# Rescheduling batch 1's norm, turn and attention work one step later, and reordering the high/low matmul passes in attention and the up projections

A Trainium2 kernel in raw Bass, reviewed for correctness before it was run.

## The reference

~~~python
import numpy as np
import jax
import jax.numpy as jnp
def _softmax(x, axis=-1):
    return jax.nn.softmax(x, axis=axis)
def _gelu(x):
    return jax.nn.gelu(x, approximate=True)
def _silu(x):
    return jax.nn.silu(x)
def _sigmoid(x):
    return jax.nn.sigmoid(x)
def _layernorm(x, axis=-1, eps=1e-05):
    m = jnp.mean(x, axis=axis, keepdims=True)
    v = jnp.var(x, axis=axis, keepdims=True)
    return (x - m) / jnp.sqrt(v + eps)
def _scatter_add(tgt, idx, src, axis=0):
    return tgt.at[idx].add(src)
def _segment_sum(src, seg, n):
    return jax.ops.segment_sum(src, seg, n)
kernel_name = 'mk_adaln_d1_jaxref_r8_2db6c0'
def setup_inputs(seed: int=0):
    np.random.seed(seed)
    _w = jnp.asarray
    def _L0_attn_setup():
        import jax, jax.numpy as jnp
        import numpy as np
        BH = 32
        BW = 32
        key = jax.random.key(seed)
        k1, k2, k3, k4 = jax.random.split(key, 4)
        B, S, K, N = (2, 256, 512, 512)
        data = jax.random.normal(k1, (B, S, K), dtype=jnp.float32)
        weight = jax.random.normal(k2, (N, K), dtype=jnp.float32) * 0.02
        bias = jax.random.normal(k3, (N,), dtype=jnp.float32) * 0.02
        Nb, Kb = (N // BH, K // BW)
        block_on = jax.random.uniform(k4, (Nb, Kb)) < 0.3
        mask = jnp.repeat(jnp.repeat(block_on, BH, axis=0), BW, axis=1).astype(jnp.int32)
        return {'data': data, 'mask': mask, 'weight': weight, 'bias': bias}
    _L0_attn_in = _L0_attn_setup()
    def _L0_ffn_setup():
        import jax, jax.numpy as jnp
        import numpy as np
        DIM = 512
        HID = 1376
        R = 16
        SCALING = 32.0 / 16.0
        def _lora_linear(x, w, a, b):
            base = jnp.einsum('bsd,od->bso', x, w)
            low = jnp.einsum('bsr,or->bso', jnp.einsum('bsd,rd->bsr', x, a), b)
            return base + low * SCALING
        key = jax.random.key(seed)
        ks = jax.random.split(key, 10)
        s_in = 1.0 / np.sqrt(DIM)
        s_hid = 1.0 / np.sqrt(HID)
        return {'x': jax.random.normal(ks[0], (4, 256, DIM), jnp.float32), 'w1': jax.random.normal(ks[1], (HID, DIM), jnp.float32) * s_in, 'w3': jax.random.normal(ks[2], (HID, DIM), jnp.float32) * s_in, 'w2': jax.random.normal(ks[3], (DIM, HID), jnp.float32) * s_hid, 'lora_A1': jax.random.normal(ks[4], (R, DIM), jnp.float32) * s_in, 'lora_B1': jax.random.normal(ks[5], (HID, R), jnp.float32) * 0.02, 'lora_A3': jax.random.normal(ks[6], (R, DIM), jnp.float32) * s_in, 'lora_B3': jax.random.normal(ks[7], (HID, R), jnp.float32) * 0.02, 'lora_A2': jax.random.normal(ks[8], (R, HID), jnp.float32) * s_hid, 'lora_B2': jax.random.normal(ks[9], (DIM, R), jnp.float32) * 0.02}
    _L0_ffn_in = _L0_ffn_setup()
    _L0_c = _w((lambda *s: np.random.randn(*s).astype(np.float32) * 0.05)(2, 512))
    _L0_wmod = _w((lambda *s: np.random.randn(*s).astype(np.float32) * 0.05)(512, 6 * 512) * 512 ** (-0.5))
    _d = {'L0_attn_data': _L0_attn_in['data'], 'L0_attn_mask': _L0_attn_in['mask'], 'L0_attn_weight': _L0_attn_in['weight'], 'L0_attn_bias': _L0_attn_in['bias'], 'L0_ffn_w1': _L0_ffn_in['w1'], 'L0_ffn_w3': _L0_ffn_in['w3'], 'L0_ffn_w2': _L0_ffn_in['w2'], 'L0_ffn_lora_A1': _L0_ffn_in['lora_A1'], 'L0_ffn_lora_B1': _L0_ffn_in['lora_B1'], 'L0_ffn_lora_A3': _L0_ffn_in['lora_A3'], 'L0_ffn_lora_B3': _L0_ffn_in['lora_B3'], 'L0_ffn_lora_A2': _L0_ffn_in['lora_A2'], 'L0_ffn_lora_B2': _L0_ffn_in['lora_B2'], 'L0_c': _L0_c, 'L0_wmod': _L0_wmod}
    _x0 = _d['L0_attn_data']
    _d['L0_attn_data'] = jax.random.normal(jax.random.fold_in(jax.random.key(seed), 1), (2, 512, 512), dtype=_x0.dtype)
    del _x0
    return _d
def reference(L0_attn_data, L0_attn_mask, L0_attn_weight, L0_attn_bias, L0_ffn_w1, L0_ffn_w3, L0_ffn_w2, L0_ffn_lora_A1, L0_ffn_lora_B1, L0_ffn_lora_A3, L0_ffn_lora_B3, L0_ffn_lora_A2, L0_ffn_lora_B2, L0_c, L0_wmod):
    def _L0_attn_ref(data, mask, weight, bias):
        import jax, jax.numpy as jnp
        import numpy as np
        BH = 32
        BW = 32
        N, K = weight.shape
        Nb, Kb = (N // BH, K // BW)
        bm = mask.reshape(Nb, BH, Kb, BW).sum(axis=(1, 3)) > 0
        wb = weight.reshape(Nb, BH, Kb, BW) * bm[:, None, :, None].astype(weight.dtype)
        w = wb.reshape(N, K)
        out = jnp.einsum('bsk,nk->bsn', data, w) + bias
        return out
    def _L0_ffn_ref(x, w1, w3, w2, lora_A1, lora_B1, lora_A3, lora_B3, lora_A2, lora_B2):
        import jax, jax.numpy as jnp
        import numpy as np
        DIM = 512
        HID = 1376
        R = 16
        SCALING = 32.0 / 16.0
        def _lora_linear(x, w, a, b):
            base = jnp.einsum('bsd,od->bso', x, w)
            low = jnp.einsum('bsr,or->bso', jnp.einsum('bsd,rd->bsr', x, a), b)
            return base + low * SCALING
        h1 = _lora_linear(x, w1, lora_A1, lora_B1)
        h3 = _lora_linear(x, w3, lora_A3, lora_B3)
        g = jax.nn.silu(h1) * h3
        return _lora_linear(g, w2, lora_A2, lora_B2)
    x = L0_attn_data
    mod = (_silu(L0_c) @ L0_wmod).reshape(L0_c.shape[0], 6, 1, -1)
    sa, ca, ga, sb, cb, gb = (mod[:, 0], mod[:, 1], mod[:, 2], mod[:, 3], mod[:, 4], mod[:, 5])
    ga = (2 * (ga >= 0) - 1) * jnp.maximum(jnp.abs(ga), 0.25)
    gb = (2 * (gb >= 0) - 1) * jnp.maximum(jnp.abs(gb), 0.25)
    h = _layernorm(x, axis=-1) * (1 + ca) + sa
    x = x + ga * _L0_attn_ref(h, L0_attn_mask, L0_attn_weight, L0_attn_bias)
    h = _layernorm(x, axis=-1) * (1 + cb) + sb
    x = x + gb * _L0_ffn_ref(h, L0_ffn_w1, L0_ffn_w3, L0_ffn_w2, L0_ffn_lora_A1, L0_ffn_lora_B1, L0_ffn_lora_A3, L0_ffn_lora_B3, L0_ffn_lora_A2, L0_ffn_lora_B2)
    return x
_drawn_inputs = setup_inputs
def setup_inputs(seed=0):
    import zlib
    import numpy as np
    out = dict(_drawn_inputs(seed))
    spreads = {}
    factors = {'L0_attn_bias': 8.0}
    for name, (base, spread) in spreads.items():
        noise = np.random.default_rng([zlib.crc32(name.encode()), seed]).standard_normal(out[name].shape)
        drawn = base * np.exp(spread * noise) if base else spread * noise
        out[name] = jnp.asarray(drawn.astype(out[name].dtype))
    for name, factor in factors.items():
        out[name] = (out[name] * factor).astype(out[name].dtype)
    return out
~~~

## The kernel before

This version passed the check below.

~~~python
from contextlib import ExitStack
import numpy as np
import concourse.bass as bass
from concourse import mybir
P = 128
ALU = mybir.AluOpType
ACT = mybir.ActivationFunctionType
AX = mybir.AxisListType
F32 = mybir.dt.float32
F32R = mybir.dt.float32r
I32 = mybir.dt.int32
B, S, D, HID, R = 2, 512, 512, 1376, 16
BLOCK = 32
SCALING = 32.0 / 16.0
EPS = 1e-05
GATE_MIN = 0.25
KT = D // P
T = S // P
TILES = B * T
NORMS = 2 * TILES
HT = -(-HID // P)
WIDTH = [min(P, HID - j * P) for j in range(HT)]
NB = D // BLOCK
SLOTS = 5
WORK = 4
EARLY_TILES = 2
RANKS = 4 * R
SHIFT_A, SCALE_A, GATE_A, SHIFT_F, SCALE_F, GATE_F = range(6)
QUAD = 32
BOTH = 0
MOD_PASSES = [[(SHIFT_A, BOTH), (SCALE_A, BOTH)],
              [(GATE_A, 1), (GATE_A, 2)],
              [(SHIFT_F, BOTH), (SCALE_F, BOTH), (GATE_F, 1), (GATE_F, 2)]]
A2_COLS = -(-HT // 2) * P
LORA_B2, LORA_B13, LORA_A13, LORA_A2 = 0, D, D + HID, D + HID + D
LORA_COLS = LORA_A2 + A2_COLS
LORA_EARLY = 2
LORA_CUTS = [(LORA_B2, LORA_B13 + P), (LORA_A13, LORA_A2 + P), (LORA_B13 + P, LORA_A13), (LORA_A2 + P, LORA_COLS)]
BLOCK_ONES, KEEP_B, KEEP_A, KEEP_BIAS = 0, P, P + 1, P + 2
CONST_COLS = P + 3
MERGES = [("merge", r) for r in range(3 * HT)]
STEP_TURNS = {0: (8,), 1: (9,), 2: (10,), 3: (11,), 5: (12,), 6: (13,), 7: (14,), 8: (15,)}
STEP_ATTN = {1: 4, 2: 5, 3: 6, 4: 7}
STEP_MOMENTS = {0: (9, 10), 1: (11, 12), 2: (13,), 3: (14,), 4: (15,)}
STEP_GATES_READ = 7
MAKER = {"h": {5: "dve", 7: "dve"}, "high": {1: "pool"},
         "low": {2: "dve", 3: "dve", 6: "dve", 7: "dve"}}
POOL_ADDS = {"x1": (0, 1, 2), "x2": (T, T + 2)}
def side_jobs():
    jobs = [("mod", 0), ("mask", 0), ("cols", 0), ("mod", 1), ("cols", 1), *MERGES[0:3]]
    for s in range(HT):
        jobs += MERGES[3 * (s + 1):3 * (s + 2)]
        jobs += [("norm", n) for n in STEP_TURNS.get(s, ())]
        if s in STEP_ATTN:
            jobs.append(("attn", STEP_ATTN[s]))
    return jobs
SIDE_JOBS = side_jobs()
SIDE = {job: n for n, job in enumerate(SIDE_JOBS)}
def build(nc, x, mask, weight, bias, ffn, lora, c, wmod, identity, consts, out):
    x_rows = x.rearrange("(b p t) d -> b p t d", b=B, p=P)
    out_rows = out.rearrange("b (p t) d -> b p t d", p=P)
    wmod_rows = wmod.rearrange("(k p) n -> p k n", p=P)
    with ExitStack() as ctx:
        def sb(name, shape, dt=F32, at=ctx):
            return at.enter_context(nc.sbuf_tensor(name, shape, dt))
        def sem(name):
            return ctx.enter_context(nc.semaphore(name))
        xt = sb("xt", [P, B, T, D])
        ht_hi = [sb(f"ht_hi{b}", [P, KT, S], F32R) for b in range(B)]
        ht_lo = [sb(f"ht_lo{b}", [P, KT, S], F32R) for b in range(B)]
        work = sb("work", [P, WORK, D])
        raw = sb("raw", [P, SLOTS, D])
        g = sb("g", [P, S])
        g_hi = [sb(f"g_hi{n}", [P, S], F32R) for n in range(2)]
        g_lo = [sb(f"g_lo{n}", [P, S], F32R) for n in range(2)]
        gate_row = sb("gate_row", [P, B, D])
        parts = sb("parts", [P, LORA_COLS], F32R)
        shift = sb("shift", [P, 2, KT, B])
        one_plus = sb("one_plus", [P, 2, KT, B])
        stats = sb("stats", [P, 2, 6])
        moments = sb("moments", [P, NORMS, 2])
        var_eps = sb("var_eps", [P, NORMS])
        rstd = sb("rstd", [P, NORMS])
        minus_half = sb("minus_half", [P, 1])
        def weight_tiles(js, at):
            for j in js:
                for n in range(2):
                    up_hi[n].append(sb(f"w{n}_hi{j}", [P, KT, WIDTH[j]], F32R, at))
                    up_lo[n].append(sb(f"w{n}_lo{j}", [P, KT, WIDTH[j]], F32R, at))
                down_hi.append(sb(f"w2_hi{j}", [P, D], F32R, at))
                down_lo.append(sb(f"w2_lo{j}", [P, D], F32R, at))
        up_hi, up_lo, down_hi, down_lo = [[], []], [[], []], [], []
        weight_tiles(range(EARLY_TILES), ctx)
        with ExitStack() as early:
            mask_sb = sb("mask_sb", [P, KT, D], I32, at=early)
            wa = sb("wa", [P, KT, D], at=early)
            wmod_sb = sb("wmod_sb", [P, KT, 6 * D], at=early)
            lora_raw = sb("lora_raw", [P, LORA_COLS], at=early)
            const = sb("const", [P, CONST_COLS], at=early)
            mask_part = sb("mask_part", [P, KT * NB], at=early)
            block_on = sb("block_on", [P, KT * NB], at=early)
            ct = sb("ct", [P, KT, B], at=early)
            silu_c = sb("silu_c", [P, KT, 1 + B, QUAD], at=early)
            mod_rows = sb("mod_rows", [2 * QUAD, D], at=early)
            bias_raw = sb("bias_raw", [2, D], at=early)
            wa_hi = [sb(f"wa_hi{k}", [P, D], F32R, at=early) for k in range(KT)]
            wa_lo = [sb(f"wa_lo{k}", [P, D], F32R, at=early) for k in range(KT)]
            gates = sb("gates", [P, D], at=early)
            ident = sb("ident", [P, P], at=early)
            bias_parts = sb("bias_parts", [2, D], F32R, at=early)
            ones = sb("ones", [2, P], F32R, at=early)
        weight_tiles(range(EARLY_TILES, HT), ctx)
        acc = [ctx.enter_context(nc.psum_tensor(f"acc{t}", [P, D], F32)) for t in range(T)]
        up_a = ctx.enter_context(nc.psum_tensor("up_a", [P, S], F32))
        up_b = ctx.enter_context(nc.psum_tensor("up_b", [P, S], F32))
        side = [ctx.enter_context(nc.psum_tensor(f"side{n}", [P, 512], F32)) for n in range(2)]
        c_loaded = sem("c_loaded")
        const_loaded = sem("const_loaded")
        ident_loaded = sem("ident_loaded")
        bias_loaded = sem("bias_loaded")
        mask_loaded = sem("mask_loaded")
        lora_loaded = [sem(f"lora_loaded{n}") for n in range(len(LORA_CUTS))]
        silu_c_ready = sem("silu_c_ready")
        bias_high_ready = sem("bias_high_ready")
        bias_ready = sem("bias_ready")
        ones_ready = sem("ones_ready")
        parts_high_ready = sem("parts_high_ready")
        parts_kept = sem("parts_kept")
        parts_ready = sem("parts_ready")
        mask_summed = sem("mask_summed")
        mask_out = sem("mask_out")
        block_on_ready = sem("block_on_ready")
        wa_masked = sem("wa_masked")
        wa_high_ready = sem("wa_high_ready")
        wa_ready = sem("wa_ready")
        mod_out = sem("mod_out")
        gates_ready = sem("gates_ready")
        cols_ready = sem("cols_ready")
        cols_out = sem("cols_out")
        gate_abs_ready = sem("gate_abs_ready")
        mod_rows_ready = sem("mod_rows_ready")
        silu_c_cleared = sem("silu_c_cleared")
        gate_sign_ready = sem("gate_sign_ready")
        gate_row_ready = sem("gate_row_ready")
        stats_ready = sem("stats_ready")
        moments_ready = sem("moments_ready")
        exponent_ready = sem("exponent_ready")
        variance_ready = sem("variance_ready")
        rstd_ready = sem("rstd_ready")
        normed = sem("normed")
        turned = sem("turned")
        made = {(what, maker): sem(f"{what}_ready_{maker}" if maker else f"{what}_ready")
                for what in MAKER for maker in ["", *sorted(set(MAKER[what].values()))]}
        attn_out = sem("attn_out")
        attn_gated = sem("attn_gated")
        merge_out = sem("merge_out")
        merged = sem("merged")
        w_high_ready = sem("w_high_ready")
        w_ready = sem("w_ready")
        h1_out = sem("h1_out")
        silu_ready = sem("silu_ready")
        h3_out = sem("h3_out")
        g_ready = sem("g_ready")
        g_high_ready = sem("g_high_ready")
        g_low_ready = sem("g_low_ready")
        down_out = sem("down_out")
        down_gated = sem("down_gated")
        rows_added = {(x, maker): sem(f"{x}_ready_{maker}") for x in POOL_ADDS for maker in ("pool", "dve")}
        stored = sem("stored")
        x_loaded = [sem(f"x_loaded{b}") for b in range(B)]
        wmod_a_loaded = [sem(f"wmod_a_loaded{k}") for k in range(KT)]
        wmod_gate_loaded = sem("wmod_gate_loaded")
        wmod_f_loaded = [sem(f"wmod_f_loaded{k}") for k in range(KT)]
        wa_loaded = [sem(f"wa_loaded{k}") for k in range(KT)]
        raw_loaded = [sem(f"raw_loaded{n}") for n in range(SLOTS)]
        side_read = {"mask": block_on_ready, "cols": cols_ready, "attn": attn_gated,
                     "merge": merged}
        def f32(ap):
            return ap.bitcast(F32)
        def weight_parts(r):
            j, n = divmod(r, 3)
            if n < 2:
                src = raw[:, r % SLOTS, 0:KT * WIDTH[j]].rearrange("p (k n) -> p k n", k=KT)
                return src, up_hi[n][j][:], up_lo[n][j][:]
            return raw[0:WIDTH[j], r % SLOTS], down_hi[j][0:WIDTH[j]], down_lo[j][0:WIDTH[j]]
        def tile_of(n):
            return n // TILES, n % T, n // T % 2
        def done(what, n):
            makers = MAKER[what]
            maker = makers.get(n, "")
            return made[what, maker], sum(makers.get(m, "") == maker for m in range(n + 1))
        def added(x, n):
            by_pool = sum(m in POOL_ADDS[x] for m in range(n + 1))
            if n in POOL_ADDS[x]:
                return rows_added[x, "pool"], by_pool
            return rows_added[x, "dve"], n + 1 - by_pool
        def mod_bank(n):
            return up_b if n == 2 else side[SIDE[("mod", n)] % 2]
        block = ctx.enter_context(nc.Block())
        @block.sync
        def _(sp):
            sp.dma_start(xt[:, 0], x_rows[0]).then_inc(x_loaded[0], 16)
            sp.dma_start(mask_sb[:], mask).then_inc(mask_loaded, 16)
            for k in range(KT):
                sp.dma_start(wmod_sb[:, k, 0:GATE_A * D], wmod_rows[:, k, 0:GATE_A * D]).then_inc(wmod_a_loaded[k], 16)
            gate_cols = slice(GATE_A * D, SHIFT_F * D)
            sp.dma_start(wmod_sb[:, :, gate_cols], wmod_rows[:, :, gate_cols]).then_inc(wmod_gate_loaded, 16)
            for k in range(KT):
                sp.dma_start(wa[:, k], weight[:, k]).then_inc(wa_loaded[k], 16)
            def load_lora(n):
                lo, hi = LORA_CUTS[n]
                sp.dma_start(lora_raw[:, lo:hi], lora[:, lo:hi]).then_inc(lora_loaded[n], 16)
            for n in range(LORA_EARLY):
                load_lora(n)
            for k in range(KT):
                sp.dma_start(wmod_sb[:, k, SHIFT_F * D:], wmod_rows[:, k, SHIFT_F * D:]).then_inc(wmod_f_loaded[k], 16)
            for r in range(3 * HT):
                if r == 3:
                    for n in range(LORA_EARLY, len(LORA_CUTS)):
                        load_lora(n)
                elif r == 5:
                    sp.dma_start(xt[:, 1], x_rows[1]).then_inc(x_loaded[1], 16)
                if r >= SLOTS:
                    sp.wait_ge(w_ready, r - SLOTS + 1)
                sp.dma_start(raw[:, r % SLOTS], ffn[r]).then_inc(raw_loaded[r % SLOTS], 16)
            for n in range(TILES):
                sp.wait_ge(*added("x2", n))
                sp.dma_start(out_rows[n // T, :, n % T], xt[:, n // T, n % T]).then_inc(stored, 16)
            sp.wait_ge(stored, 16 * TILES)
        @block.gpsimd
        def _(pool):
            nc.gpsimd.memset(silu_c[:], 0.0).then_inc(silu_c_cleared, 1)
            nc.gpsimd.memset(minus_half[:], -0.5).then_inc(exponent_ready, 1)
            pool.wait_ge(exponent_ready, 1)
            def root(i):
                pool.wait_ge(moments_ready, i + 1)
                nc.gpsimd.tensor_scalar(var_eps[:, i:i + 1], moments[:, i, 1:2], EPS, None,
                                        ALU.add).then_inc(variance_ready, 1)
                pool.wait_ge(variance_ready, i + 1)
                nc.gpsimd.tensor_tensor(rstd[:, i:i + 1], var_eps[:, i:i + 1], minus_half[:],
                                        ALU.pow).then_inc(rstd_ready, 1)
            def high(n):
                b, t, _ = tile_of(n)
                pool.wait_ge(*done("h", n))
                nc.gpsimd.tensor_copy(ht_hi[b][:, :, t * P:(t + 1) * P],
                                      work[:, n % WORK].rearrange("p (k s) -> p k s", k=KT)
                                      ).then_inc(made["high", "pool"], 1)
            def low(n):
                b, t, _ = tile_of(n)
                pool.wait_ge(*done("high", n))
                nc.gpsimd.tensor_tensor(
                    ht_lo[b][:, :, t * P:(t + 1) * P], work[:, n % WORK].rearrange("p (k s) -> p k s", k=KT),
                    f32(ht_hi[b][:, :, t * P:(t + 1) * P]), ALU.subtract).then_inc(made["low", ""], 1)
            def gate_rows(n, roots, lows):
                pool.wait_ge(gates_ready, n // B + 1)
                pool.wait_ge(rstd_ready, roots)
                pool.wait_ge(made["low", ""], lows)
                if n >= B:
                    pool.wait_ge(attn_gated, T * (n - B + 1))
                nc.gpsimd.partition_broadcast(gate_row[:, n % B], gates[n * QUAD:n * QUAD + 1]
                                              ).then_inc(gate_row_ready, 1)
                pool.wait_ge(gate_row_ready, n + 1)
            def add_rows(x, n, gated):
                b, t = divmod(n, T)
                pool.wait_ge(gated, n + 1)
                nc.gpsimd.tensor_tensor(xt[:, b, t], work[:, t], xt[:, b, t], ALU.add
                                        ).then_inc(rows_added[x, "pool"], 1)
            for i in range(T):
                root(i)
            low(0)
            high(1)
            low(1)
            gate_rows(0, 4, 2)
            add_rows("x1", 0, attn_gated)
            add_rows("x1", 1, attn_gated)
            root(4)
            root(5)
            add_rows("x1", 2, attn_gated)
            root(6)
            root(7)
            gate_rows(1, 8, 2)
            low(4)
            low(5)
            gate_rows(2, 8, 4)
            root(8)
            root(9)
            low(8)
            root(10)
            low(9)
            root(11)
            root(12)
            low(10)
            root(13)
            low(11)
            root(14)
            root(15)
            gate_rows(3, NORMS, 8)
            for i in range(12, NORMS):
                low(i)
            for n in POOL_ADDS["x2"]:
                add_rows("x2", n, down_gated)
        @block.scalar
        def _(act):
            act.dma_start(ident[:], identity).then_inc(ident_loaded, 16)
            act.dma_start(ct[:], c).then_inc(c_loaded, 16)
            act.dma_start(const[:], consts).then_inc(const_loaded, 16)
            act.dma_start(bias_raw[:], bias).then_inc(bias_loaded, 16)
            act.wait_ge(c_loaded, 16)
            act.wait_ge(silu_c_cleared, 1)
            nc.scalar.activation(silu_c[:, :, BOTH, 0:B], ct[:], ACT.Silu).then_inc(silu_c_ready, 1)
            nc.scalar.activation(silu_c[:, :, 1:1 + B, 0], ct[:], ACT.Silu).then_inc(silu_c_ready, 1)
            act.wait_ge(bias_loaded, 16)
            nc.scalar.activation(bias_parts[:], bias_raw[:], ACT.Copy).then_inc(bias_high_ready, 1)
            def modulation(n):
                act.wait_ge(mod_out, 2 * n + 1)
                if n:
                    act.wait_ge(cols_out, n)
                nc.scalar.activation(mod_rows[:], mod_bank(2 * n)[0:2 * QUAD], ACT.Copy
                                     ).then_inc(mod_rows_ready, 1)
            def modulate(i):
                b, t, second = tile_of(i)
                act.wait_ge(turned, i + 1)
                act.wait_ge(cols_ready, second + 1)
                src = side[SIDE[("norm", i)] % 2] if i >= TILES else acc[i % T]
                for k in range(KT):
                    last = nc.scalar.activation(
                        work[:, i % WORK, k * P:(k + 1) * P], src[:, k * P:(k + 1) * P], ACT.Identity,
                        bias=shift[:, second, k, b:b + 1], scale=one_plus[:, second, k, b:b + 1])
                last.then_inc(made["h", ""], 1)
            def high(i):
                b, t, second = tile_of(i)
                act.wait_ge(*done("h", i))
                if second:
                    act.wait_ge(attn_out, T * (b + 1))
                nc.scalar.activation(ht_hi[b][:, :, t * P:(t + 1) * P],
                                     work[:, i % WORK].rearrange("p (k s) -> p k s", k=KT),
                                     ACT.Copy).then_inc(made["high", ""], 1)
            def weight_high(r):
                act.wait_ge(merged, r + 1)
                src, dst, _ = weight_parts(r)
                nc.scalar.activation(dst, src, ACT.Copy).then_inc(w_high_ready, 1)
            def gate_abs(n):
                rows = slice(n * 2 * QUAD, (n + 1) * 2 * QUAD)
                act.wait_ge(mod_out, n + 2)
                nc.scalar.activation(g[rows], mod_bank(n + 1)[rows], ACT.Abs, scale=2.0
                                     ).then_inc(gate_abs_ready, 1)
            def lora_high(n):
                lo, hi = LORA_CUTS[n]
                act.wait_ge(lora_loaded[n], 16)
                nc.scalar.activation(parts[:, lo:hi], lora_raw[:, lo:hi], ACT.Copy).then_inc(parts_high_ready, 1)
            def masked_weight_high(k):
                act.wait_ge(wa_masked, k + 1)
                nc.scalar.activation(wa_hi[k][:], wa[:, k], ACT.Copy).then_inc(wa_high_ready, 1)
            modulation(0)
            modulate(0)
            high(0)
            masked_weight_high(0)
            masked_weight_high(1)
            modulate(1)
            masked_weight_high(2)
            masked_weight_high(3)
            gate_abs(0)
            modulate(2)
            high(2)
            modulate(3)
            high(3)
            lora_high(0)
            lora_high(1)
            modulation(1)
            gate_abs(1)
            modulate(4)
            high(4)
            modulate(6)
            high(5)
            weight_high(0)
            high(6)
            high(7)
            weight_high(1)
            weight_high(2)
            lora_high(2)
            lora_high(3)
            for s in range(B * HT):
                w = WIDTH[s % HT]
                more = s + 1 < HT
                act.wait_ge(h1_out, s + 1)
                if s:
                    act.wait_ge(g_low_ready, s)
                else:
                    act.wait_ge(gates_ready, 2)
                nc.scalar.activation(g[0:w], up_a[0:w], ACT.Silu).then_inc(silu_ready, 1)
                if more:
                    weight_high(3 * (s + 1))
                act.wait_ge(g_ready, s + 1)
                nc.scalar.activation(g_hi[s % 2][0:w], g[0:w], ACT.Copy).then_inc(g_high_ready, 1)
                if more:
                    weight_high(3 * (s + 1) + 1)
                    weight_high(3 * (s + 1) + 2)
                for n in STEP_TURNS.get(s, ()):
                    modulate(n)
                    high(n)
        @block.vector
        def _(dve):
            def moment(i):
                b, t, second = tile_of(i)
                if second:
                    dve.wait_ge(*added("x1", T * b + t))
                else:
                    dve.wait_ge(x_loaded[b], 16)
                if i >= 2:
                    dve.wait_ge(moments_ready, i - 1)
                nc.vector.bn_stats(stats[:, i % 2], xt[:, b, t]).then_inc(stats_ready, 1)
                dve.wait_ge(stats_ready, i + 1)
                nc.vector.bn_aggr(moments[:, i], stats[:, i % 2]).then_inc(moments_ready, 1)
            def norm(i):
                b, t, _ = tile_of(i)
                dve.wait_ge(rstd_ready, i + 1)
                if i >= WORK:
                    dve.wait_ge(*done("low", i - WORK))
                nc.vector.tensor_scalar(work[:, i % WORK], xt[:, b, t], moments[:, i, 0:1], rstd[:, i:i + 1],
                                        ALU.subtract, ALU.mult).then_inc(normed, 1)
            def modulate(n):
                b, _, second = tile_of(n)
                dve.wait_ge(cols_ready, second + 1)
                dve.wait_ge(turned, n + 1)
                src = side[SIDE[("norm", n)] % 2] if n >= TILES else acc[n % T]
                for k in range(KT):
                    last = nc.vector.tensor_scalar(
                        work[:, n % WORK, k * P:(k + 1) * P], src[:, k * P:(k + 1) * P],
                        one_plus[:, second, k, b:b + 1], shift[:, second, k, b:b + 1], ALU.mult, ALU.add)
                last.then_inc(made["h", "dve"], 1)
            def low(n):
                b, t, _ = tile_of(n)
                dve.wait_ge(*done("high", n))
                nc.vector.tensor_tensor(
                    ht_lo[b][:, :, t * P:(t + 1) * P], work[:, n % WORK].rearrange("p (k s) -> p k s", k=KT),
                    f32(ht_hi[b][:, :, t * P:(t + 1) * P]), ALU.subtract).then_inc(made["low", "dve"], 1)
            def columns(n):
                dve.wait_ge(cols_out, n + 1)
                src = side[SIDE[("cols", n)] % 2][:, 0:KT * 2 * QUAD].rearrange("p (k g b) -> p k g b", k=KT, g=2)
                nc.vector.tensor_copy(shift[:, n], src[:, :, 0, 0:B])
                nc.vector.tensor_scalar(one_plus[:, n], src[:, :, 1, 0:B], 1.0, None, ALU.add
                                        ).then_inc(cols_ready, 1)
            def attn_end(a):
                b, t = divmod(a, T)
                dve.wait_ge(attn_out, a + 1)
                dve.wait_ge(gate_row_ready, b + 1)
                src = side[SIDE[("attn", a)] % 2] if a >= T else acc[a]
                nc.vector.tensor_tensor(work[:, t], src[:], gate_row[:, b], ALU.mult).then_inc(attn_gated, 1)
                if a in POOL_ADDS["x1"]:
                    return
                dve.wait_ge(attn_gated, a + 1)
                nc.vector.tensor_tensor(xt[:, b, t], work[:, t], xt[:, b, t], ALU.add
                                        ).then_inc(rows_added["x1", "dve"], 1)
            def merge(r):
                src, _, _ = weight_parts(r)
                rows = WIDTH[r // 3] if r % 3 == 2 else P
                cols = D if r % 3 == 2 else KT * WIDTH[r // 3]
                dve.wait_ge(raw_loaded[r % SLOTS], 16 * (r // SLOTS + 1))
                dve.wait_ge(merge_out, r + 1)
                w = raw[0:rows, r % SLOTS, 0:cols]
                nc.vector.scalar_tensor_tensor(w, side[SIDE[("merge", r)] % 2][0:rows, 0:cols], SCALING, w,
                                               ALU.mult, ALU.add).then_inc(merged, 1)
            def weight_low(r):
                src, high, low = weight_parts(r)
                dve.wait_ge(w_high_ready, r + 1)
                nc.vector.tensor_tensor(low, src, f32(high), ALU.subtract).then_inc(w_ready, 1)
            def down_end(n):
                b, t = divmod(n, T)
                dve.wait_ge(down_out, n + 1)
                dve.wait_ge(gate_row_ready, B + b + 1)
                if b:
                    dve.wait_ge(*added("x2", n - T))
                nc.vector.tensor_tensor(work[:, t], acc[t][:], gate_row[:, b], ALU.mult).then_inc(down_gated, 1)
                if n in POOL_ADDS["x2"]:
                    return
                dve.wait_ge(down_gated, n + 1)
                nc.vector.tensor_tensor(xt[:, b, t], work[:, t], xt[:, b, t], ALU.add
                                        ).then_inc(rows_added["x2", "dve"], 1)
            moment(0)
            moment(1)
            norm(0)
            moment(2)
            norm(1)
            moment(3)
            norm(2)
            norm(3)
            dve.wait_ge(const_loaded, 16)
            nc.vector.tensor_scalar(ones[:], const[0:2, 0:P], 0.0, 1.0, ALU.mult, ALU.add).then_inc(ones_ready, 1)
            dve.wait_ge(bias_high_ready, 1)
            nc.vector.scalar_tensor_tensor(bias_parts[:], f32(bias_parts[:]), const[0:2, KEEP_BIAS:KEEP_BIAS + 1],
                                           bias_raw[:], ALU.mult, ALU.add).then_inc(bias_ready, 1)
            dve.wait_ge(mask_loaded, 16)
            nc.vector.tensor_reduce(mask_part[:], mask_sb[:].rearrange("p k (n c) -> p (k n) c", c=BLOCK),
                                    AX.X, ALU.add).then_inc(mask_summed, 1)
            dve.wait_ge(mask_out, 1)
            nc.vector.tensor_scalar(block_on[:], side[SIDE[("mask", 0)] % 2][:, 0:KT * NB], 0.0, None,
                                    ALU.is_gt).then_inc(block_on_ready, 1)
            columns(0)
            dve.wait_ge(block_on_ready, 1)
            def mask_weight(k):
                dve.wait_ge(wa_loaded[k], 16)
                blocks = wa[:, k].rearrange("p (n c) -> p n c", c=BLOCK)
                nc.vector.tensor_tensor(blocks, blocks,
                                        block_on[:, k * NB:(k + 1) * NB].unsqueeze(2).broadcast_to([P, NB, BLOCK]),
                                        ALU.mult).then_inc(wa_masked, 1)
            mask_weight(0)
            for k in range(KT):
                if k + 1 < KT:
                    mask_weight(k + 1)
                dve.wait_ge(wa_high_ready, k + 1)
                nc.vector.tensor_tensor(wa_lo[k][:], wa[:, k], f32(wa_hi[k][:]), ALU.subtract).then_inc(wa_ready, 1)
            def gates_of(n):
                rows = slice(n * 2 * QUAD, (n + 1) * 2 * QUAD)
                dve.wait_ge(gate_abs_ready, n + 1)
                nc.vector.tensor_scalar(gates[rows], mod_bank(n + 1)[rows], 0.0, -0.5,
                                        ALU.is_ge, ALU.add).then_inc(gate_sign_ready, 1)
                dve.wait_ge(gate_sign_ready, n + 1)
                nc.vector.scalar_tensor_tensor(gates[rows], g[rows], 2 * GATE_MIN, gates[rows], ALU.max, ALU.mult
                                               ).then_inc(gates_ready, 1)
            def lora_part(n):
                lo, hi = LORA_CUTS[n]
                keep = KEEP_A if n % 2 else KEEP_B
                dve.wait_ge(parts_high_ready, n + 1)
                nc.vector.scalar_tensor_tensor(parts[:, lo:hi], f32(parts[:, lo:hi]), const[:, keep:keep + 1],
                                               lora_raw[:, lo:hi], ALU.mult, ALU.add).then_inc(parts_ready, 1)
            gates_of(0)
            low(2)
            attn_end(0)
            low(3)
            attn_end(1)
            moment(4)
            lora_part(0)
            norm(4)
            moment(5)
            lora_part(1)
            attn_end(2)
            norm(5)
            attn_end(3)
            moment(6)
            moment(7)
            norm(6)
            columns(1)
            norm(7)
            modulate(5)
            merge(0)
            modulate(7)
            merge(1)
            weight_low(0)
            merge(2)
            low(6)
            low(7)
            weight_low(1)
            gates_of(1)
            lora_part(2)
            lora_part(3)
            moment(8)
            norm(8)
            for s in range(B * HT):
                w = WIDTH[s % HT]
                more = s + 1 < HT
                if s == STEP_GATES_READ:
                    dve.wait_ge(gate_row_ready, 2 * B)
                if s + 1 <= HT:
                    weight_low(3 * (s + 1) - 1)
                if more:
                    merge(3 * (s + 1))
                    weight_low(3 * (s + 1))
                dve.wait_ge(silu_ready, s + 1)
                dve.wait_ge(h3_out, s + 1)
                nc.vector.tensor_tensor(g[0:w], up_b[0:w], g[0:w], ALU.mult).then_inc(g_ready, 1)
                if more:
                    merge(3 * (s + 1) + 1)
                    merge(3 * (s + 1) + 2)
                dve.wait_ge(g_high_ready, s + 1)
                nc.vector.tensor_tensor(g_lo[s % 2][0:w], g[0:w], f32(g_hi[s % 2][0:w]),
                                        ALU.subtract).then_inc(g_low_ready, 1)
                if more:
                    weight_low(3 * (s + 1) + 1)
                if s in STEP_ATTN:
                    attn_end(STEP_ATTN[s])
                for n in STEP_MOMENTS.get(s, ()):
                    moment(n)
                for n in STEP_TURNS.get(s + 1, ()):
                    norm(n)
                if s == HT:
                    for n in range(T):
                        down_end(n)
            for n in range(T, TILES):
                down_end(n)
        @block.tensor
        def _(pe):
            def free_side(job):
                n = SIDE[job]
                if n >= 2:
                    kind, index = SIDE_JOBS[n - 2]
                    if kind == "norm":
                        pe.wait_ge(*done("h", index))
                    elif kind == "mod":
                        pe.wait_ge(*((gates_ready, 1) if index else (mod_rows_ready, 1)))
                    else:
                        pe.wait_ge(side_read[kind], index + 1)
                return side[n % 2]
            def turn(i):
                dst = free_side(("norm", i)) if i >= TILES else acc[i % T]
                pe.wait_ge(normed, i + 1)
                for k in range(KT):
                    last = nc.tensor.transpose(dst[:, k * P:(k + 1) * P], work[:, i % WORK, k * P:(k + 1) * P],
                                               ident[:])
                last.then_inc(turned, 1)
            def modulation(n):
                dst = up_b if n == 2 else free_side(("mod", n))
                for k in range(KT):
                    if n != 1:
                        pe.wait_ge((wmod_f_loaded if n else wmod_a_loaded)[k], 16)
                    elif k == 0:
                        pe.wait_ge(wmod_gate_loaded, 16)
                    for q, (vector, variant) in enumerate(MOD_PASSES[n]):
                        last = nc.tensor.matmul(dst[q * QUAD:(q + 1) * QUAD], silu_c[:, k, variant],
                                                wmod_sb[:, k, vector * D:(vector + 1) * D],
                                                start=(k == 0), stop=(k == KT - 1))
                last.then_inc(mod_out, 1)
            def columns(n):
                dst = free_side(("cols", n))
                pe.wait_ge(mod_rows_ready, n + 1)
                for k in range(KT):
                    last = nc.tensor.transpose(dst[:, k * 2 * QUAD:(k + 1) * 2 * QUAD],
                                               mod_rows[:, k * P:(k + 1) * P], ident[0:2 * QUAD, 0:2 * QUAD])
                last.then_inc(cols_out, 1)
            def attention(a):
                b, t = divmod(a, T)
                dst = free_side(("attn", a)) if a >= T else acc[a]
                pe.wait_ge(*done("low", TILES * b + t))
                nc.tensor.matmul(dst[:], ones[:], bias_parts[:], start=True, stop=False)
                for k in range(KT):
                    if a == 0:
                        pe.wait_ge(wa_ready, k + 1)
                    hi, lo = (h[b][:, k, t * P:(t + 1) * P] for h in (ht_hi, ht_lo))
                    nc.tensor.matmul(dst[:], hi, wa_hi[k][:], start=False, stop=False)
                    nc.tensor.matmul(dst[:], hi, wa_lo[k][:], start=False, stop=False)
                    last = nc.tensor.matmul(dst[:], lo, wa_hi[k][:], start=False, stop=(k == KT - 1))
                last.then_inc(attn_out, 1)
            def merge(r):
                j, n = divmod(r, 3)
                w = WIDTH[j]
                dst = free_side(("merge", r))
                if n < 2:
                    rows = slice(n * RANKS, (n + 1) * RANKS)
                    for k in range(KT):
                        last = nc.tensor.matmul(dst[:, k * w:(k + 1) * w],
                                                parts[rows, LORA_A13 + k * P:LORA_A13 + (k + 1) * P],
                                                parts[rows, LORA_B13 + j * P:LORA_B13 + j * P + w],
                                                start=True, stop=True)
                else:
                    rows = slice((j % 2) * RANKS, (j % 2 + 1) * RANKS)
                    at = LORA_A2 + (j // 2) * P
                    last = nc.tensor.matmul(dst[0:w], parts[rows, at:at + w], parts[rows, LORA_B2:LORA_B2 + D],
                                            start=True, stop=True)
                last.then_inc(merge_out, 1)
            def up(s, n, dst, signal):
                b, j = divmod(s, HT)
                w = WIDTH[j]
                pe.wait_ge(w_ready, 3 * j + n + 1)
                for k in range(KT):
                    nc.tensor.matmul(dst[0:w], up_hi[n][j][:, k], ht_hi[b][:, k], start=(k == 0), stop=False)
                    nc.tensor.matmul(dst[0:w], up_hi[n][j][:, k], ht_lo[b][:, k], start=False, stop=False)
                    last = nc.tensor.matmul(dst[0:w], up_lo[n][j][:, k], ht_hi[b][:, k], start=False,
                                            stop=(k == KT - 1))
                last.then_inc(signal, 1)
            def down(s, t):
                b, j = divmod(s, HT)
                w = WIDTH[j]
                pe.wait_ge(g_low_ready, s + 1)
                pe.wait_ge(w_ready, 3 * j + 3)
                if j == 0:
                    pe.wait_ge(*((down_gated, t + 1) if b else (attn_gated, t + 1)))
                hi, lo = (h[s % 2][0:w, t * P:(t + 1) * P] for h in (g_hi, g_lo))
                nc.tensor.matmul(acc[t][:], hi, down_hi[j][0:w], start=(j == 0), stop=False)
                nc.tensor.matmul(acc[t][:], hi, down_lo[j][0:w], start=False, stop=False)
                last = nc.tensor.matmul(acc[t][:], lo, down_hi[j][0:w], start=False, stop=(j == HT - 1))
                if j == HT - 1:
                    last.then_inc(down_out, 1)
            pe.wait_ge(ident_loaded, 16)
            for i in range(T):
                turn(i)
            pe.wait_ge(silu_c_ready, 2)
            modulation(0)
            pe.wait_ge(const_loaded, 16)
            pe.wait_ge(mask_summed, 1)
            nc.tensor.matmul(free_side(("mask", 0))[:, 0:KT * NB], const[:, BLOCK_ONES:BLOCK_ONES + P], mask_part[:],
                             start=True, stop=True).then_inc(mask_out, 1)
            columns(0)
            modulation(1)
            pe.wait_ge(ones_ready, 1)
            pe.wait_ge(bias_ready, 1)
            attention(0)
            attention(1)
            attention(2)
            attention(3)
            modulation(2)
            turn(4)
            turn(5)
            columns(1)
            pe.wait_ge(parts_ready, LORA_EARLY)
            merge(0)
            turn(6)
            merge(1)
            turn(7)
            merge(2)
            pe.wait_ge(*done("low", 5))
            pe.wait_ge(*done("low", 7))
            for s in range(B * HT):
                more = s + 1 < HT
                if s == HT:
                    pe.wait_ge(*done("low", NORMS - 1))
                if s:
                    pe.wait_ge(silu_ready, s)
                up(s, 0, up_a, h1_out)
                if s == 0:
                    pe.wait_ge(parts_ready, len(LORA_CUTS))
                if more:
                    merge(3 * (s + 1))
                pe.wait_ge(*((g_ready, s) if s else (gates_ready, 2)))
                up(s, 1, up_b, h3_out)
                if more:
                    merge(3 * (s + 1) + 1)
                for t in range(T):
                    if s:
                        down(s - 1, t)
                    if t == 1 and more:
                        merge(3 * (s + 1) + 2)
                for n in STEP_TURNS.get(s, ()):
                    turn(n)
                if s in STEP_ATTN:
                    attention(STEP_ATTN[s])
            for t in range(T):
                down(B * HT - 1, t)
def launch_inputs(x, mask, weight, bias, w1, w3, w2, a1, b1, a3, b3, a2, b2, c, wmod):
    def by_feature(m):
        return m.reshape(KT, P, -1).transpose(1, 0, 2)
    ffn = np.zeros((3 * HT, P, D), np.float32)
    for j, w in enumerate(WIDTH):
        for n, up in enumerate((w1, w3)):
            ffn[3 * j + n, :, 0:KT * w] = by_feature(up[j * P:j * P + w].T).reshape(P, KT * w)
        ffn[3 * j + 2, 0:w] = w2[:, j * P:j * P + w].T
    def stack(rows):
        return np.tile(rows, (RANKS // R, 1))
    lora = np.zeros((P, LORA_COLS), np.float32)
    for n, (a, b) in enumerate(((a1, b1), (a3, b3))):
        rows = slice(n * RANKS, (n + 1) * RANKS)
        lora[rows, LORA_B13:LORA_B13 + HID] = stack(b.T)
        lora[rows, LORA_A13:LORA_A13 + D] = stack(a)
        lora[rows, LORA_B2:LORA_B2 + D] = stack(b2.T)
    for j, w in enumerate(WIDTH):
        at = LORA_A2 + (j // 2) * P
        lora[(j % 2) * RANKS:(j % 2 + 1) * RANKS, at:at + w] = stack(a2[:, j * P:j * P + w])
    p = np.arange(P)
    consts = np.zeros((P, CONST_COLS), np.float32)
    consts[:, BLOCK_ONES:BLOCK_ONES + P] = p[:, None] // BLOCK == p // BLOCK
    consts[:, KEEP_B] = -(p // (2 * R) % 2)
    consts[:, KEEP_A] = -(p // R % 2)
    consts[:, KEEP_BIAS] = -(p % 2)
    return {
        "x": x.reshape(B * S, D),
        "mask": by_feature(mask.T),
        "weight": by_feature(weight.T),
        "bias": np.tile(bias, (2, 1)),
        "ffn": ffn,
        "lora": lora,
        "c": by_feature(c.T),
        "wmod": wmod,
        "identity": np.eye(P, dtype=np.float32),
        "consts": consts,
    }
def kernel(L0_attn_data, L0_attn_mask, L0_attn_weight, L0_attn_bias, L0_ffn_w1, L0_ffn_w3, L0_ffn_w2,
           L0_ffn_lora_A1, L0_ffn_lora_B1, L0_ffn_lora_A3, L0_ffn_lora_B3, L0_ffn_lora_A2, L0_ffn_lora_B2,
           L0_c, L0_wmod):
    import concourse.bacc as bacc
    from concourse.bass_utils import run_bass_kernel_spmd
    given = (L0_attn_data, L0_attn_mask, L0_attn_weight, L0_attn_bias, L0_ffn_w1, L0_ffn_w3, L0_ffn_w2,
             L0_ffn_lora_A1, L0_ffn_lora_B1, L0_ffn_lora_A3, L0_ffn_lora_B3, L0_ffn_lora_A2, L0_ffn_lora_B2,
             L0_c, L0_wmod)
    nc = bacc.Bacc("TRN2", target_bir_lowering=False, num_devices=1, dynamic_dma_scratch_size=1024)
    arrays, args = {}, {}
    for name, a in launch_inputs(*(np.asarray(g) for g in given)).items():
        a = np.ascontiguousarray(a)
        arrays[f"in_{name}"] = a
        args[name] = nc.dram_tensor(f"in_{name}", a.shape, mybir.dt.from_np(a.dtype), kind="ExternalInput").ap()
    out = nc.dram_tensor("out", (B, S, D), F32, kind="ExternalOutput").ap()
    build(nc, out=out, **args)
    return run_bass_kernel_spmd(nc, [arrays], core_ids=[0]).results[0]["out"]
~~~

## The change

The change lets the tensor engine start as soon as the high parts of its operands exist. In `attention` and `up`, all passes on available high parts run first, and the waits for the low parts move to just before the passes that read them. The work of batch 1 (`STEP_TURNS`, `STEP_ATTN`, `STEP_MOMENTS`) moves one feed-forward step later. `moment(8)` and `norm(8)` leave the stretch before the loop, so the first step begins sooner.

~~~diff
--- before.py
+++ after.py
@@ -38,11 +38,11 @@
 LORA_CUTS = [(LORA_B2, LORA_B13 + P), (LORA_A13, LORA_A2 + P), (LORA_B13 + P, LORA_A13), (LORA_A2 + P, LORA_COLS)]
 BLOCK_ONES, KEEP_B, KEEP_A, KEEP_BIAS = 0, P, P + 1, P + 2
 CONST_COLS = P + 3
 MERGES = [("merge", r) for r in range(3 * HT)]
-STEP_TURNS = {0: (8,), 1: (9,), 2: (10,), 3: (11,), 5: (12,), 6: (13,), 7: (14,), 8: (15,)}
-STEP_ATTN = {1: 4, 2: 5, 3: 6, 4: 7}
-STEP_MOMENTS = {0: (9, 10), 1: (11, 12), 2: (13,), 3: (14,), 4: (15,)}
+STEP_TURNS = {1: (8,), 2: (9,), 3: (10,), 4: (11,), 6: (12,), 7: (13,), 8: (14,), 9: (15,)}
+STEP_ATTN = {2: 4, 3: 5, 4: 6, 5: 7}
+STEP_MOMENTS = {0: (8,), 1: (9, 10), 2: (11, 12), 3: (13,), 4: (14,), 5: (15,)}
 STEP_GATES_READ = 7
 MAKER = {"h": {5: "dve", 7: "dve"}, "high": {1: "pool"},
          "low": {2: "dve", 3: "dve", 6: "dve", 7: "dve"}}
 POOL_ADDS = {"x1": (0, 1, 2), "x2": (T, T + 2)}
@@ -552,10 +552,8 @@
             weight_low(1)
             gates_of(1)
             lora_part(2)
             lora_part(3)
-            moment(8)
-            norm(8)
             for s in range(B * HT):
                 w = WIDTH[s % HT]
                 more = s + 1 < HT
                 if s == STEP_GATES_READ:
@@ -628,17 +626,19 @@
                 last.then_inc(cols_out, 1)
             def attention(a):
                 b, t = divmod(a, T)
                 dst = free_side(("attn", a)) if a >= T else acc[a]
-                pe.wait_ge(*done("low", TILES * b + t))
+                pe.wait_ge(*done("high", TILES * b + t))
                 nc.tensor.matmul(dst[:], ones[:], bias_parts[:], start=True, stop=False)
-                for k in range(KT):
-                    if a == 0:
-                        pe.wait_ge(wa_ready, k + 1)
-                    hi, lo = (h[b][:, k, t * P:(t + 1) * P] for h in (ht_hi, ht_lo))
-                    nc.tensor.matmul(dst[:], hi, wa_hi[k][:], start=False, stop=False)
-                    nc.tensor.matmul(dst[:], hi, wa_lo[k][:], start=False, stop=False)
-                    last = nc.tensor.matmul(dst[:], lo, wa_hi[k][:], start=False, stop=(k == KT - 1))
+                passes = [(ht_hi, wa_hi), (ht_hi, wa_lo), (ht_lo, wa_hi)]
+                for n, (h, wa_part) in enumerate(passes):
+                    if n == 2:
+                        pe.wait_ge(*done("low", TILES * b + t))
+                    for k in range(KT):
+                        if a == 0 and n < 2:
+                            pe.wait_ge((wa_high_ready, wa_ready)[n], k + 1)
+                        last = nc.tensor.matmul(dst[:], h[b][:, k, t * P:(t + 1) * P], wa_part[k][:], start=False,
+                                                stop=(n == 2 and k == KT - 1))
                 last.then_inc(attn_out, 1)
             def merge(r):
                 j, n = divmod(r, 3)
                 w = WIDTH[j]
@@ -658,14 +658,18 @@
                 last.then_inc(merge_out, 1)
             def up(s, n, dst, signal):
                 b, j = divmod(s, HT)
                 w = WIDTH[j]
-                pe.wait_ge(w_ready, 3 * j + n + 1)
-                for k in range(KT):
-                    nc.tensor.matmul(dst[0:w], up_hi[n][j][:, k], ht_hi[b][:, k], start=(k == 0), stop=False)
-                    nc.tensor.matmul(dst[0:w], up_hi[n][j][:, k], ht_lo[b][:, k], start=False, stop=False)
-                    last = nc.tensor.matmul(dst[0:w], up_lo[n][j][:, k], ht_hi[b][:, k], start=False,
-                                            stop=(k == KT - 1))
+                pe.wait_ge(w_high_ready, 3 * j + n + 1)
+                for m, (weight, h) in enumerate([(up_hi, ht_hi), (up_lo, ht_hi), (up_hi, ht_lo)]):
+                    if m == 1:
+                        pe.wait_ge(w_ready, 3 * j + n + 1)
+                    elif m == 2 and s == 0:
+                        pe.wait_ge(*done("low", 5))
+                        pe.wait_ge(*done("low", 7))
+                    for k in range(KT):
+                        last = nc.tensor.matmul(dst[0:w], weight[n][j][:, k], h[b][:, k],
+                                                start=(m == 0 and k == 0), stop=(m == 2 and k == KT - 1))
                 last.then_inc(signal, 1)
             def down(s, t):
                 b, j = divmod(s, HT)
                 w = WIDTH[j]
@@ -705,10 +709,9 @@
             turn(6)
             merge(1)
             turn(7)
             merge(2)
-            pe.wait_ge(*done("low", 5))
-            pe.wait_ge(*done("low", 7))
+            pe.wait_ge(*done("high", 7))
             for s in range(B * HT):
                 more = s + 1 < HT
                 if s == HT:
                     pe.wait_ge(*done("low", NORMS - 1))
~~~

## The check

The check is the build for the chip, then a run in the instruction-level simulator with its race detector on. The run must end, and the outputs must be finite and agree with the reference within bounds. The ways it can end:

A. it passes
B. a data race: two accesses to the same memory (SBUF, PSUM or DRAM) that nothing orders, a PSUM bank conflict among them
C. a semaphore race: a wait that different increments can meet, or an increment or clear that is not ordered with a wait and can change what the wait sees
D. deadlock or hang: instructions wait on each other for ever, whether the build finds the cycle, the simulator stops, or the run times out
E. NaN or inf turns up in an output or on the way
F. wrong values: finite, but they differ from the reference by more than the check allows
G. a read of memory that was never written or still holds another tile's data, or an access out of bounds
H. the build refuses the kernel: no space, an operand or instruction that the hardware rules do not allow, or a check of the builder such as low-precision accumulation
I. the chip stops the program with an error

## The review, before the run

**Pass order in `attention`.** The first two passes read `ht_hi` behind `pe.wait_ge(*done("high", TILES * b + t))`. For tile 1 that is the pool's semaphore at 1, for the others ACT's. The third pass waits `done("low", ...)`. At `a == 0`, `wa_hi[k]` is covered by `wa_high_ready` and `wa_lo[k]` by `wa_ready`. `start` comes only from the bias matmul and `stop` only from the last product. Safe.

**Pass order in `up`.** `up_hi` is covered by `w_high_ready >= 3j+n+1` and `up_lo` by `w_ready`; each semaphore has one producing engine, which works in r order. `done("high", 7)` is ACT's count 7 (tiles 0, 2 to 7), so tiles 4 to 7 of `ht_hi[0]` are written and the `acc` banks have been read by `modulate`. The low waits are both 4 and come before the third pass at `s == 0`. Safe.

**Deadlock.**
- `norm(8)` at DVE step 0 needs `root(8)`, which needs `moment(8)` just before it; the pool's earlier `gate_rows(2, 8, 4)` depends only on work before the loop.
- `moment(10)` at step 1 feeds `root(10)` after `low(8)`, which needs ACT step 1.
- `gate_rows(3)` needs `moment(15)` and `attn_gated` 8 (both DVE step 5) and `low(11)`, whose `high(11)` is at ACT step 4. All precede the DVE wait at `STEP_GATES_READ = 7`.

No cycle found.

**Side banks.** `side_jobs()` derives from the same tables and matches the PE order: three merges, turn, attention. `free_side` waits on the reader two jobs back. Safe.

**`work` slots.** `attn_end(4)` writes slot 0 after attention(4), which waited for `low(8)`. `norm(12)` waits for `low(8)`. Safe.

**SBUF reuse.** The `early` tensors are freed, and weight tiles 2 to 10 take the same bytes. The fit forces this: about 119.6 KB of lasting tensors plus 108.5 KB of late tiles nearly fills the 224 KiB partition that the Trainium skill's SBUF page gives, less the 1024-byte scratch. Offsets below are from the start of the early region, before small padding.

- Late tiles 2 to 9 take 12288 bytes each, so tile 10 begins at 98304. Its width is 96: `w0_hi` 98304, `w0_lo` 99840, `w1_hi` 101376, `w1_lo` 102912 to 104448, `w2_hi` to 106496.
- Early: `lora_raw` ends at 78208, `wa_hi` starts near 84908, `wa_lo` near 93100, `gates` near 101292, `ident` near 103340 to 103852, then `bias_parts` and `ones`.

A tile j is merged in step j-1, and its PE merges come before that step's turns and attention. The merge chain therefore orders only PE reads from step j-2 or earlier.

- `wa_hi`, `wa_lo`, `bias_parts`, `ones`: last read by attention(7), now in step 5. They overlap tiles 8 to 10 only, written from step 7. Safe.
- `gates`: overlaps tile 10; the step 7 wait covers it.
- `ident`: last read by `turn(15)`, which was in step 8 and is now in step 9. It lies inside `w1_lo10`, written by DVE `weight_low(31)` in step 9.

In PE step 9 the order is merge(30), merge(31), down(8,0), down(8,1), merge(32), down(8,2), down(8,3), `turn(15)`. DVE in step 9 runs `merge(31)`, `merge(32)`, waits `g_high_ready` 10, writes `g_lo`, then runs `weight_low(31)`. That waits `w_high_ready` 32, which ACT raises before `modulate(15)`.

DVE's newest knowledge of PE is thus `merge_out` 33, before `turn(15)`. Nothing on DVE waits for `turned` 16. In the other direction, `turn(15)` waits `normed` 16 and `merged` 32, neither of which follows `weight_low(31)`. The identity is read by PE and overwritten by DVE with no order.

Formerly `turn(15)` in step 8 preceded merge(30), so the merge chain covered it. Padding of up to about 590 bytes keeps `ident` inside `w1_lo10`.

**Least trust:** `9: (15,)` in `STEP_TURNS` against the reuse of `ident`'s bytes by tile 10. If the detector missed it, tile 15 could be transposed with a damaged identity.

**Numerics.** Only the order of fp32 accumulation changes.

A 6%, B 86%, C 1%, D 2%, E 0.5%, F 3%, G 1%, H 0.5%, I 0%

Forecast: B

## The result

The version read memory that it had not written, or went out of bounds.

~~~text
RuntimeError: Attempt to read data for sbuf tensor ident (id: 59) accessed memory that's potentially conflicting with
  - w1_lo10 (line 65, 
~~~

## The repair

A later version passed the same check. Against the failing version:

~~~diff
--- before.py
+++ after.py
@@ -39,7 +39,7 @@
 BLOCK_ONES, KEEP_B, KEEP_A, KEEP_BIAS = 0, P, P + 1, P + 2
 CONST_COLS = P + 3
 MERGES = [("merge", r) for r in range(3 * HT)]
-STEP_TURNS = {1: (8,), 2: (9,), 3: (10,), 4: (11,), 6: (12,), 7: (13,), 8: (14,), 9: (15,)}
+STEP_TURNS = {1: (8,), 2: (9,), 3: (10,), 4: (11,), 6: (12, 13), 7: (14,), 8: (15,)}
 STEP_ATTN = {2: 4, 3: 5, 4: 6, 5: 7}
 STEP_MOMENTS = {0: (8,), 1: (9, 10), 2: (11, 12), 3: (13,), 4: (14,), 5: (15,)}
 STEP_GATES_READ = 7
~~~

## Why

**The fault.** The line that causes it is the last entry of `STEP_TURNS`, changed from `8: (15,)` to `9: (15,)`. It moves `turn(15)`, the last reader of `ident`, from step 8 to step 9, past the point that protected its bytes.

`ident` is allocated in the `early` stack, which is closed before `weight_tiles(range(EARLY_TILES, HT), ctx)`. Late weight tiles therefore take the same bytes. Counted from the start of that region, without padding:

- The early tensors put `ident` at 103340 to 103852.
- Tiles 2 to 9 take 8 × 12288 = 98304 bytes. Tile 10 has width 96, so `w1_lo10` covers 102912 to 104448.

The tool's message, as far as it is printed, names this pair.

**Order of events in step 9.** `HT` is 11, so `more` still holds at s = 9 and the merges are 30, 31 and 32. After `merge(32)` the tensor engine runs `down(8, 2)` and `down(8, 3)`, six matmuls, and then `turn(15)`, which reads `ident[:]`.

The vector engine runs `merge(31)` and `merge(32)`, writes `g_lo`, and then runs `weight_low(3 * (s + 1) + 1)`. That is `weight_low(31)`, with j = 10 and n = 1, and it writes `w1_lo10`.

- `weight_low(31)` waits for `w_high_ready` 32. Together with the `merge(32)` before it, it is behind `merge_out` 33 at most, which PE raises before `turn(15)`. Nothing before it waits for `turned` 16.
- `turn(15)` waits for `normed` 16 and, through `free_side`, for `merged` 32. Neither comes from `weight_low(31)` or anything after it.

The write may thus come before the read, and the simulator refused the read of `ident` as conflicting with `w1_lo10`. The result is case G.

**Why the earlier version held.** With `turn(15)` in PE step 8, it preceded `merge(30)` and `merge(31)` in PE's program order. The chain `merge_out` 32, `merged` 32, `w_high_ready` 32, `weight_low(31)` then put the overwrite after the last read.

**The repair.** One line changes: `6: (12, 13), 7: (14,), 8: (15,)`. Its working part is `8: (15,)`, which puts the last `ident` read back before `merge(30)` and restores the chain above. That orders the two accesses, so it is a cure and not a silencing of the check. Moving 13 into step 6 and 14 into step 7 makes room so that step 8 again holds one turn. The norms follow, since `norm` is driven by `STEP_TURNS.get(s + 1, ())`, and so does `SIDE_JOBS`, which is built from the same table.

The new pass order in `attention` and `up`, the `done("high", 7)` wait before the loop, the moved `STEP_ATTN` and `STEP_MOMENTS`, and the removal of `moment(8)` and `norm(8)` have nothing to do with it. All of them stand unchanged in the version that passed.

**Not settled.** The message names no instruction; `turn(15)` follows from the code as the only `ident` read without order against that write. The text is cut after the first conflicting tensor. It also does not show how close the two were in time.

## On a chip

Yes, it could do harm: if `weight_low(31)` lands before or during `turn(15)`, the transposes of tile 15 use a partly or wholly overwritten identity and that tile's output rows come out wrong, with timing deciding whether it happens. This rests on the code, which puts both tensors on the same bytes, and on the Trainium skill's architecture overview, which says the engines run independently and unsynchronised access to the same memory is a real hazard. No chip run is shown.

## The review in hindsight

The review found the cause and both tensors but chose the wrong letter: B at 86%, G at 1%. The deciding step was right: it placed `ident` inside `w1_lo10` by byte counts and then showed that "Nothing on DVE waits for `turned` 16".

The step that went wrong is the jump from "The identity is read by PE and overwritten by DVE with no order" to a race report. It assumed, without checking, that the race detector would be the first to object.

`ident` and `w1_lo10` are separate `nc.sbuf_tensor` allocations, and `ident` belongs to a stack already closed. An unordered late read of `ident` can therefore also be a read of bytes that belong to another tensor by then, which is what G covers. The review's remark about what happens "If the detector missed it" went straight to damaged values and left that check out. The code showed the double ownership; it did not by itself show which report would come first, so the odds should have been split between B and G.

## What to carry to other kernels

When a schedule table moves an operation later, list every buffer it reads, small constants such as an identity included, and find what later takes those bytes. Check that the new position still comes before the event that the overwriting engine waits for; a one-step shift can carry the last reader past it. Where a freed tensor's bytes are reused by another tensor, missing order can be reported as a conflicting read as well as a race.
